# A change to a kernel

A Trainium2 kernel in raw Bass. Each change is traced through the code before it is run; then its result is given, and at the end why.

## The inputs

From the reference program:

~~~python
kernel_name = 'mk_seq_postln_d1_jaxref_r8_fb465f'
_drawn_inputs = setup_inputs
def setup_inputs(seed: int=0):
    np.random.seed(seed)
    _w = jnp.asarray
    def _L0_attn_setup():
        import jax, jax.numpy as jnp
        import numpy as np
        HEADS = 16
        DIM_HEAD = 64
        HEIGHT = 16
        KERNEL = 5
        DILATION = 1
        ALPHA = 32 ** 2
        def stable_softmax(t, axis=-1, alpha=ALPHA):
            t = t / alpha
            t = t - jax.lax.stop_gradient(jnp.max(t, axis=axis, keepdims=True))
            return jax.nn.softmax(t * alpha, axis=axis)
        key = jax.random.key(seed)
        ks = jax.random.split(key, 5)
        b, n, dim = (4, 4097, 128)
        inner = HEADS * DIM_HEAD
        x = jax.random.normal(ks[0], (b, n, dim), dtype=jnp.float32)
        w_qkv = jax.random.normal(ks[1], (dim, 3 * inner), dtype=jnp.float32) * dim ** (-0.5)
        w_out = jax.random.normal(ks[2], (inner, dim), dtype=jnp.float32) * inner ** (-0.5)
        b_out = jax.random.normal(ks[3], (dim,), dtype=jnp.float32) * 0.02
        w_th = jax.random.normal(ks[4], (HEADS, HEADS), dtype=jnp.float32) * HEADS ** (-0.5)
        return {'x': x, 'w_qkv': w_qkv, 'w_out': w_out, 'b_out': b_out, 'w_th': w_th}
    _L0_attn_in = _L0_attn_setup()
    def _L0_ffn_setup():
        import jax, jax.numpy as jnp
        import numpy as np
        EPS = 1e-08
        def _ternary_linear(x, w):
            alpha = jnp.mean(jnp.abs(w))
            w_t = jnp.sign(w) * (jnp.abs(w) > 0.5 * alpha).astype(w.dtype)
            w_q = w + jax.lax.stop_gradient(w_t - w)
            d = x.shape[-1]
            rms = jnp.sqrt(jnp.sum(x * x, axis=-1, keepdims=True)) / jnp.sqrt(jnp.asarray(d, x.dtype))
            x_norm = x / (rms + EPS)
            return jnp.einsum('bsd,fd->bsf', x_norm, w_q)
        key = jax.random.key(seed)
        k1, k2, k3 = jax.random.split(key, 3)
        d_model, d_ff = (128, 512)
        B, S = (4, 512)
        x = jax.random.normal(k1, (B, S, d_model), dtype=jnp.float32)
        w_up = jax.random.normal(k2, (d_ff, d_model), dtype=jnp.float32) * 0.02
        w_down = jax.random.normal(k3, (d_model, d_ff), dtype=jnp.float32) * 0.02
        return {'x': x, 'w_up': w_up, 'w_down': w_down}
    _L0_ffn_in = _L0_ffn_setup()
    _d = {'L0_attn_x': _L0_attn_in['x'], 'L0_attn_w_qkv': _L0_attn_in['w_qkv'], 'L0_attn_w_out': _L0_attn_in['w_out'], 'L0_attn_b_out': _L0_attn_in['b_out'], 'L0_attn_w_th': _L0_attn_in['w_th'], 'L0_ffn_w_up': _L0_ffn_in['w_up'], 'L0_ffn_w_down': _L0_ffn_in['w_down']}
    _x0 = _d['L0_attn_x']
    _d['L0_attn_x'] = jax.random.normal(jax.random.fold_in(jax.random.key(seed), 1), (2, 1024, 128), dtype=_x0.dtype)
    del _x0
    return _d
def setup_inputs(seed=0):
    import zlib
    import numpy as np
    out = dict(_drawn_inputs(seed))
    spreads = {}
    factors = {'L0_attn_b_out': 2.782}
    for name, (base, spread) in spreads.items():
        noise = np.random.default_rng([zlib.crc32(name.encode()), seed]).standard_normal(out[name].shape)
        drawn = base * np.exp(spread * noise) if base else spread * noise
        out[name] = jnp.asarray(drawn.astype(out[name].dtype))
    for name, factor in factors.items():
        out[name] = (out[name] * factor).astype(out[name].dtype)
    return out
~~~

## The kernel

This version passes the check below. Parts that the changes do not touch are left out, as marked.

~~~python
import concourse.bass as bass
from concourse import mybir
from contextlib import ExitStack
F32 = mybir.dt.float32
F32R = mybir.dt.float32r
BF16 = mybir.dt.bfloat16
ALU = mybir.AluOpType
ACT = mybir.ActivationFunctionType
AX = mybir.AxisListType
RADD = bass.bass_isa.ReduceOp.add
B, N, D = 2, 1024, 128
H, DH = 16, 64
# ... lines 13 to 15 left out
BLK = 16
SEG = BLK + 1
WIN = 3 * SEG - 1
PITCH = 64
IL = 8
ITER_TOK = 512
ITERS = B * N // ITER_TOK
IBLK = ITER_TOK // BLK
CHUNK = 256
CBLK = CHUNK // BLK
CPAIR = CBLK // 2
STEP_BLK = 4
SLOTS = IBLK // STEP_BLK
TILES = 2 * STEP_BLK
NEG = -float(2.0 ** 100)
LEAD = 2 * BLK
SCALE = float(DH) ** -0.5
EPS_LN, EPS_RMS = 1e-5, 1e-8
TPI = ITER_TOK // P
CT = CHUNK // P
# ... lines 36 to 42 stand in the diff
def attention_ffn(nc, x, w_qkv, w_out, b_out, w_th, w_up, w_down, out, pt_rows):
    ctx = ExitStack()
    with ctx:
        def sb(name, shape, dt=F32):
            return ctx.enter_context(nc.sbuf_tensor(name, shape, dt))
        def sem(name):
            return ctx.enter_context(nc.semaphore(name))
# ... lines 50 to 73 left out
        xw = [sb(f"xw{i}", [P, CPAIR, 2, P], F32R) for i in range(2)]
# ... lines 75 to 81 left out
        gT, gTh, gTl = [sb("gT", [P, FT, CHUNK])], [sb("gTh", [P, FT, CHUNK], F32R)], [sb("gTl", [P, FT, CHUNK], F32R)]
# ... lines 83 to 96 left out
        with ExitStack() as prep:
            def pb(name, shape, dt=F32):
                return prep.enter_context(nc.sbuf_tensor(name, shape, dt))
# ... lines 100 to 105 left out
            R = pb("R", [P, H, P])
# ... lines 107 to 109 left out
        with ExitStack() as last:
            high5 = last.enter_context(nc.sbuf_tensor("gTh5", [P, FT, CHUNK], F32R))
            low5 = last.enter_context(nc.sbuf_tensor("gTl5", [P, FT, CHUNK], F32R))
            gT.append(last.enter_context(nc.sbuf_tensor("gT6", [P, FT, CHUNK], F32)))
            gTh.append(last.enter_context(nc.sbuf_tensor("gTh6", [P, FT, CHUNK], F32R)))
            gTl.append(last.enter_context(nc.sbuf_tensor("gTl6", [P, FT, CHUNK], F32R)))
            gT.append(last.enter_context(nc.sbuf_tensor("gT5", [P, FT, CHUNK], F32)))
            gTh.append(high5)
            gTl.append(low5)
            gsq = last.enter_context(nc.sbuf_tensor("gsq", [P, FT, CHUNK], F32))
            for n in range(6, 8):
                x1n.append(last.enter_context(nc.sbuf_tensor(f"x1n{n}", [P, CT, P], F32)))
                y2.append(last.enter_context(nc.sbuf_tensor(f"y2_{n}", [P, CT, P], F32)))
        with ExitStack() as attention:
            def ab(name, shape, dt=F32):
                return attention.enter_context(nc.sbuf_tensor(name, shape, dt))
# ... lines 126 to 129 left out
            AT = ab("AT", [P, 2, 512], F32R)
# ... lines 131 to 135 left out
        bank = [ctx.enter_context(nc.psum_tensor(f"bank{i}", [P, 512], F32)) for i in range(8)]
        S_BANK, F_BANK, Y_BANK, T_BANK, C_BANK, O_BANK = 0, [1, 3], [2, 3], 4, [5, 6], 7
# ... lines 138 to 149 left out
        s_Y, s_Ye = sem("s_Y"), sem("s_Ye")
        s_S, s_max, s_sub, s_exp, s_sum, s_rec, s_norm = map(sem, (
            "s_S", "s_max", "s_sub", "s_exp", "s_sum", "s_rec", "s_norm"))
        s_T, s_ATh, s_ATl = map(sem, ("s_T", "s_ATh", "s_ATl"))
        s_C, s_CTh, s_CTl = map(sem, ("s_C", "s_CTh", "s_CTl"))
        s_O = sem("s_O")
        s_xr = [sem("s_xr"), sem("s_xr_last")]
        f_stage, f_aT, f_res, f_st, f_var, f_vin, f_roots, f_den, f_scales, f_ratio, f_x1n = map(sem, (
            "f_stage", "f_aT", "f_res", "f_st", "f_var", "f_vin", "f_roots", "f_den", "f_scales", "f_ratio", "f_x1n"))
        f_xT, f_xTh, f_xTl, f_up, f_gelu, f_gh, f_gl, f_sq, f_sum = map(sem, (
            "f_xT", "f_xTh", "f_xTl", "f_up", "f_gelu", "f_gh", "f_gl", "f_sq", "f_sum"))
# ... lines 161 to 180 left out
        def fill_no(kind, i):
            return next(n for n, f in enumerate(ALLF) if f[:2] == (kind, i)) + 1
# ... lines 183 to 193 left out
        def need(eng, semaphore, count):
            if count > 0:
                eng.wait_ge(semaphore, count)
        def pieces(I, par):
            n = 0
            for q in range(2):
                for a in range(3):
                    s0 = 1 + (I % 2) * ITER_TOK + par * CHUNK + BLK * (q + a - 2)
# ... lines 202 to 204 left out
        def landed(c):
            return 16 * sum(pieces(*divmod(d, 2)) for d in range(c + 1))
# ... lines 207 to 209 left out
            return 16 * sum(row_parts(m) for m in range(n + 1))
        def own(n):
            return n - 4 if n >= CHUNKS - 2 else n % 2
# ... lines 213 to 227 stand in the diff
        def at_bank(n):
            return bank[AT_BANK.get(n, F_BANK[1])]
        def xt_bank(n):
            return bank[XT_BANK.get(n, F_BANK[1])]
        def dn_bank(n):
# ... lines 233 to 244 stand in the diff
            return [8 * (i // 2) + i % 2 + 2 * k for k in range(4)]
        def pair(b):
            return heads(b // 2)[2 * (b % 2):2 * (b % 2) + 2]
# ... lines 248 to 250 left out
        def Y_out(b, chunk_par, h0):
            return Yb[chunk_par][:, :, IL * h0:IL * h0 + 2 * IL].rearrange("p t (h i) -> p h t i", i=IL)
        def ct_view(buf, sc, q):
# ... lines 254 to 260 stand in the diff
        @block.sync
        def _(sp):
            def wk_load(half):
# ... lines 264 to 278 left out
            def window(I, par):
                b = I // 2
                for q in range(2):
                    for a in range(3):
                        s0 = 1 + (I % 2) * ITER_TOK + par * CHUNK + BLK * (q + a - 2)
                        own = slice(64 * q + SEG * a, 64 * q + SEG * a + BLK)
                        if s0 < 1:
                            sp.dma_start(raw[own, 0, :], zrow[0:BLK, :]).then_inc(s_raw, 16)
                            first, last = 1, CPAIR
                        elif s0 + CHUNK > N:
                            rest = min(BLK, N - s0 - (CPAIR - 1) * 2 * BLK)
                            tail = s0 + (CPAIR - 1) * 2 * BLK
                            sp.dma_start(raw[own.start:own.start + rest, CPAIR - 1, :], x[b, tail:tail + rest, :]).then_inc(s_raw, 16)
                            if rest < BLK:
                                sp.dma_start(raw[own.stop - 1:own.stop, CPAIR - 1, :], x[b, 0:1, :]).then_inc(s_raw, 16)
                            first, last = 0, CPAIR - 1
                        else:
                            first, last = 0, CPAIR
                        src = x[b, s0 + 2 * BLK * first:s0 + 2 * BLK * last, :].rearrange("(m s) c -> s m c", s=2 * BLK)
                        sp.dma_start(raw[own, first:last, :], src[0:BLK]).then_inc(s_raw, 16)
                    if I % 2 == 0 and par == 0:
                        row = 64 * q + BLK
                        sp.dma_start(raw[row:row + SEG + 1:SEG, :, :],
# ... lines 302 to 363 left out
        def _(pool):
# ... lines 365 to 370 left out
            nc.gpsimd.memset(xT17[:, 0:3:2, 0:2, 0:BLK], 0.0).then_inc(s_zero, 1)
# ... lines 372 to 376 left out
            for r in range(2):
                for f in range(2):
                    own = m[0:IL, r, f, :, 2 * SEG:WIN]
                    nc.gpsimd.affine_select(out=own, in_=own, compare_op=ALU.is_ge, fill=NEG, base=IL * f,
                                            pattern=[[0, 2], [-1, BLK]], channel_multiplier=1).then_inc(s_mask, 1)
                    nc.gpsimd.memset(m[0:IL, r, f, :, 2 * SEG - 1:2 * SEG], NEG)
            for f in range(2):
                nc.gpsimd.memset(m[0:IL, 0, f, :, 0:BLK], NEG)
                nc.gpsimd.memset(m[0:IL, 0, f, 0, SEG:SEG + BLK], NEG).then_inc(s_mask, 1)
# ... lines 386 to 392 left out
            def rows_high(c):
                pool.wait_ge(s_raw, landed(c))
                need(pool, s_C, 8 * (c - 1))
                nc.gpsimd.tensor_copy(xw[c % 2][used, :, 0, :], raw[used, :, :]).then_inc(s_xwh, 1)
            def rows_low(c):
                pool.wait_ge(s_xwh, c + 1)
                nc.gpsimd.tensor_tensor(xw[c % 2][used, :, 1, :], raw[used, :, :], f32(xw[c % 2][used, :, 0, :]),
# ... lines 400 to 409 left out
            def variance_roots(n):
                pool.wait_ge(f_vin, n + 1)
                need(pool, f_ratio, n - 1)
                tt(roots[n % 2][:, :, :], var_in[n % 2][:, :, :], exps[:, 1, :].unsqueeze(1).broadcast_to([P, 2, CT]),
                   ALU.pow).then_inc(f_roots, 1)
            def hidden_low(n, t):
                pool.wait_ge(f_gh, 2 * n + t + 1)
                need(pool, f_dn, n)
                o = slice(2 * t, 2 * t + 2)
                tt(gTl[gset(n)][:, o, :], gT[gset(n)][:, o, :], f32(gTh[gset(n)][:, o, :]), ALU.subtract).then_inc(f_gl, 1)
            def hidden_root(n):
                pool.wait_ge(f_hss, n + 1)
                tt(hroot[:, :], hss[:, :], exps[:, 1, :], ALU.pow).then_inc(f_hroot, 1)
            def last_root(n):
                pool.wait_ge(f_var2, n + 1)
                need(pool, f_out, CT * (n - 1))
# ... lines 426 to 432 stand in the diff
                        hidden_root(n)
                normalise(s)
                for n, k in ffn(s):
                    if k == 0:
                        variance_roots(n)
                    if k == 6:
                        last_root(n)
                if s % 4 == 1 and s < STEPS - 4:
# ... lines 441 to 451 stand in the diff
            last_root(6)
            last_root(7)
        @block.scalar
        def _(act):
# ... lines 456 to 463 left out
            def fills(fs):
                for kind, i, bk, who in fs:
# ... lines 466 to 470 left out
                    elif kind == "w":
                        copy(wT[:, 4 * i:4 * i + 4, :], bank[bk][:, :].rearrange("p (t c) -> p t c", t=4)).then_inc(s_eva, 1)
                    elif kind == "g":
# ... lines 474 to 476 left out
                    elif kind == "p":
                        hs = heads(i)
                        copy(PT[:, hs[0]:hs[-1] + 1:2, :], bank[bk][:, :].rearrange("p (t c) -> p t c", t=4)).then_inc(s_eva, 1)
                    elif kind == "m":
                        o = Mh[:, :, 32 * i:32 * i + 32].rearrange("p h (a b) -> p a h b", b=IL)
                        copy(o, bank[bk][:, :].rearrange("p (a h b) -> p a h b", a=4, b=IL)).then_inc(s_eva, 1)
                    elif kind == "t" and i == 0:
                        copy(wuT[:, :], bank[bk][:, :]).then_inc(s_eva, 1)
                    elif kind == "t":
                        copy(wdT[:, :, :], bank[bk][:, :].rearrange("p (t c) -> p t c", t=4)).then_inc(s_eva, 1)
            fills(FILLS)
            for b in range(8):
                act.wait_ge(s_Y, b + 1)
                copy(Y_first(b), bank[Y_BANK[b % 2]][:, :].rearrange("p (h t i) -> p h t i", h=2, i=IL)).then_inc(s_Ye, 1)
                if b % 2 == 1:
                    fills(BETWEEN[b // 2])
                if b == 3:
                    act.wait_ge(s_evd, read_no("D", "x", 0))
                    copy(xT17[:, 0, 2:IBLK + 2, 0:BLK], bank[0][:, :].rearrange("p (u s) -> p u s", s=BLK))
                    copy(xT17[:, 1, 0:2, 0:BLK], bank[0][:, 512 - LEAD:512].rearrange("p (u s) -> p u s", s=BLK)).then_inc(s_keys, 1)
            def ct_hi(s):
                if s % 4 == 0:
                    need(act, s_O, s // 4 - 1)
# ... lines 500 to 502 left out
            def at_hi(s):
                act.wait_ge(s_T, s + 1)
                copy(AT[:, 0, :], bank[T_BANK][:, :]).then_inc(s_ATh, 1)
            def y_out(s, b):
                if s < STEPS - 4:
                    if s % 4 == 0 and b == 0:
                        need(act, s_S, s)
                    part = 8 + 2 * s + b
                    act.wait_ge(s_Y, part + 1)
                    copy(Y_out(b, part // 8 % 2, 2 * (part % 8)),
                         bank[y_bank(s, b)][:, :].rearrange("p (h t i) -> p h t i", h=2, i=IL)).then_inc(s_Ye, 1)
            def stage(n):
                need(act, f_aT, n)
                add_bias = lambda o, i: nc.scalar.activation(o, i, ACT.Identity, bias=b_sb[:, 0:1])
                if n % 4 < 3:
                    act.wait_ge(s_O, n + 1)
                    add_bias(attnS[:, :], bank[O_BANK][:, 0:CHUNK]).then_inc(f_stage, 1)
                else:
                    add_bias(attnS[:, CHUNK - 1:CHUNK], bosT[:, n // 4:n // 4 + 1])
                    act.wait_ge(s_O, n + 1)
                    add_bias(attnS[:, 0:CHUNK - 1], bank[O_BANK][:, 0:CHUNK - 1]).then_inc(f_stage, 1)
            def x1_hi(n):
                act.wait_ge(f_xT, n + 1)
                need(act, f_up, 2 * n)
                copy(x1Th[:, :], xt_bank(n)[:, 0:CHUNK]).then_inc(f_xTh, 1)
            def gelu(n, t):
                act.wait_ge(f_up, 2 * n + t + 1)
                if n < 5:
                    need(act, f_ss, n)
                elif n == 7:
                    act.wait_ge(f_gl, 10)
                nc.scalar.activation(gT[gset(n)][:, 2 * t:2 * t + 2, :], up_bank(n, t)[:, :].rearrange("p (f c) -> p f c", f=2),
                                     ACT.Gelu).then_inc(f_gelu, 1)
            def hidden_high(n, t):
                act.wait_ge(f_gelu, 2 * n + t + 1)
                need(act, f_dn, {5: 0, 6: 0, 7: 5}.get(n, n))
                o = slice(2 * t, 2 * t + 2)
                copy(gTh[gset(n)][:, o, :], gT[gset(n)][:, o, :]).then_inc(f_gh, 1)
# ... lines 541 to 551 stand in the diff
                act.wait_ge(f_dn, n + 1)
                need(act, f_back, n)
                copy(dS[:, :], dn_bank(n)[:, 0:CHUNK]).then_inc(f_dS, 1)
            def result(n):
                act.wait_ge(f_shift2, n + 1)
                for i in range(CT):
                    nc.scalar.activation(y2[own(n)][:, i, :], y2[own(n)][:, i, :], ACT.Identity, scale=rstd2[n % 2][:, i:i + 1],
                                         bias=shift2[n % 2][:, i:i + 1]).then_inc(f_out, 1)
            for s in range(STEPS):
                if s == LAG + 1:
                    act.wait_ge(s_pt, 32)
                if s == FIRST[0] - 1:
                    act.wait_ge(s_small, 32)
                if LAG < s <= TURN:
                    ct_hi(s - LAG - 1)
                if 0 < s < TURN:
                    y_out(s, 0)
                if LAG <= s <= TURN:
                    at_hi(s - LAG)
                if s == 0 or s == TURN:
                    y_out(s, 0)
                if s >= TURN:
                    ct_hi(s - 2)
                    at_hi(s - 1)
                if s > TURN:
                    y_out(s, 0)
# ... lines 578 to 591 stand in the diff
                    y_out(s, 1)
                if s < len(IN_STEP):
                    fills(IN_STEP[s])
                for n, k in ffn(s):
# ... lines 596 to 635 stand in the diff
            x1_hi(7)
            down_out(6)
            gelu(7, 0)
            hidden_high(7, 0)
            gelu(7, 1)
            hidden_high(7, 1)
# ... lines 642 to 648 stand in the diff
            flat = out.rearrange("b n c -> (b n) c")
            t0 = B * N - P + 1
            act.dma_start(flat[t0:t0 + 112, :], y2[own(7)][0:112, 1, :]).then_inc(f_store[own(7)], 16)
# ... lines 652 to 654 left out
        def _(dve):
# ... lines 656 to 658 left out
            def fills(fs):
                for kind, i, bk, who in fs:
# ... lines 661 to 663 left out
                    if kind == "x":
                        dve.wait_ge(s_eva, read_no("A", kind, i))
                        if i > 0:
                            v.tensor_copy(xT17[:, i, 2:IBLK + 2, 0:BLK], bank[bk][:, :].rearrange("p (u s) -> p u s", s=BLK))
                        if i == 2:
                            v.tensor_copy(xT17[:, i + 1, 0:2, 0:BLK],
                                          bank[bk][:, 512 - LEAD:512].rearrange("p (u s) -> p u s", s=BLK))
                        elif i % 2 == 1:
                            v.tensor_copy(xT17[:, i - 1:i + 1, :, BLK],
# ... lines 673 to 675 left out
                    elif kind == "w":
                        v.tensor_copy(wT[:, 4 * i:4 * i + 4, :], bank[bk][:, :].rearrange("p (t c) -> p t c", t=4)).then_inc(s_evd, 1)
                    elif kind == "g":
# ... lines 679 to 684 left out
                    elif kind == "p":
                        hs = heads(i)
                        v.tensor_copy(PT[:, hs[0]:hs[-1] + 1:2, :], bank[bk][:, :].rearrange("p (t c) -> p t c", t=4)).then_inc(s_evd, 1)
                    elif kind == "m":
# ... lines 689 to 694 left out
                    elif kind == "a":
# ... lines 696 to 699 left out
                    elif kind == "v0":
                        v.tensor_copy(v0T[:, :], bank[bk][:, 0:16]).then_inc(s_evd, 1)
                    elif kind == "bos":
# ... lines 703 to 724 left out
            def ct_lo(s):
                for q in range(2):
                    dve.wait_ge(s_CTh, 2 * s + 1 + q)
                    v.tensor_tensor(ct_view(CTl[s // 4 % 2], s % 4, q), c_view(s, q),
                                    ct_view(f32(CTh[s // 4 % 2][:, :, :]), s % 4, q), ALU.subtract).then_inc(s_CTl, 1)
# ... lines 730 to 733 left out
            def shift(s):
# ... lines 735 to 739 left out
                v.tensor_tensor(E[k][:, :, 0:WIN], scores, mx[k][:, :].unsqueeze(2).broadcast_to([P, TILES, WIN]),
                                ALU.subtract).then_inc(s_sub, 1)
# ... lines 742 to 747 left out
            def residual(n):
                dve.wait_ge(f_aT, n + 1)
                dve.wait_ge(s_xr[n == 7], rows_done(n) if n < 7 else 16 * row_parts(n))
                need(dve, f_x1n, CT * n)
                v.tensor_tensor(res[:, :, :], at_bank(n)[:, 0:CHUNK].rearrange("p (t c) -> p t c", t=CT),
                                xr[n == 7][:, :, :], ALU.add).then_inc(f_res, 1)
                dve.wait_ge(f_res, n + 1)
                for i in range(CT):
                    v.bn_stats(st[:, i, :], res[:, i, :]).then_inc(f_st, 1)
                dve.wait_ge(f_st, CT * (n + 1))
                for i in range(CT):
                    v.bn_aggr(mv[n % 2][:, i, :], st[:, i, :]).then_inc(f_var, 1)
                dve.wait_ge(f_var, CT * (n + 1))
                need(dve, f_roots, n - 1)
                v.tensor_tensor(var_in[n % 2][:, :, :], mv[n % 2][:, :, 1].unsqueeze(1).broadcast_to([P, 2, CT]), eps_ln[:, :, :],
                                ALU.add).then_inc(f_vin, 1)
# ... lines 764 to 777 left out
            def x1_lo(n):
                dve.wait_ge(f_xTh, n + 1)
                v.tensor_tensor(x1Tl[:, :], xt_bank(n)[:, 0:CHUNK], f32(x1Th[:, :]), ALU.subtract).then_inc(f_xTl, 1)
            def hidden_high(n, t):
                dve.wait_ge(f_gelu, 2 * n + t + 1)
                need(dve, f_dn, n)
                o = slice(2 * t, 2 * t + 2)
                v.tensor_copy(gTh[gset(n)][:, o, :], gT[gset(n)][:, o, :]).then_inc(f_gh, 1)
            def hidden_low(n, t):
                dve.wait_ge(f_gh, 2 * n + t + 1)
                need(dve, f_dn, {5: 0, 6: 0, 7: 5}.get(n, n))
                o = slice(2 * t, 2 * t + 2)
                v.tensor_tensor(gTl[gset(n)][:, o, :], gT[gset(n)][:, o, :], f32(gTh[gset(n)][:, o, :]), ALU.subtract).then_inc(f_gl, 1)
            def hidden_sum(n):
                dve.wait_ge(f_ss, n + 1)
                need(dve, f_hroot, n)
                v.tensor_scalar(hss[:, :], ss_bank(n)[:, CHUNK:CHUNK + CT], 1.0 / FF, None, ALU.mult).then_inc(f_hss, 1)
            def second_sum(n):
                dve.wait_ge(f_hroot, n + 1)
                dve.wait_ge(f_back, n + 1)
                dve.wait_ge(f_ratio, n + 1)
                v.scalar_tensor_tensor(out=weight[:, :], in0=hroot[:, :], scalar=EPS_RMS, in1=ratio[:, n % 4, :],
                                       op0=ALU.add, op1=ALU.mult).then_inc(f_weight, 1)
                v.tensor_scalar(hden[:, :], hroot[:, :], EPS_RMS, None, ALU.add).then_inc(f_hden, 1)
                dve.wait_ge(f_weight, n + 1)
                need(dve, f_store[own(n)], stored(n) - 16 * row_parts(n))
                for i in range(CT):
                    v.scalar_tensor_tensor(out=y2[own(n)][:, i:i + 1, :], in0=x1n[own(n)][:, i:i + 1, :],
                                           scalar=weight[:, i:i + 1], in1=dn_bank(n)[:, P * i:P * i + P].unsqueeze(1),
                                           op0=ALU.mult, op1=ALU.add).then_inc(f_y2, 1)
                dve.wait_ge(f_hden, n + 1)
                v.scalar_tensor_tensor(out=floor[:, :], in0=hden[:, :], scalar=EPS_LN, in1=hden[:, :],
                                       op0=ALU.mult, op1=ALU.mult).then_inc(f_floor, 1)
            def second_norm(n):
                for i in range(CT):
                    dve.wait_ge(f_y2, CT * n + 1 + i)
                    v.bn_stats(st2[:, i, :], y2[own(n)][:, i, :]).then_inc(f_st2, 1)
                dve.wait_ge(f_st2, CT * (n + 1))
                for i in range(CT):
                    v.bn_aggr(mv2[n % 2][:, i, :], st2[:, i, :]).then_inc(f_agg2, 1)
                dve.wait_ge(f_agg2, CT * (n + 1))
                need(dve, f_rstd2, n)
                dve.wait_ge(f_floor, n + 1)
                v.tensor_tensor(var2[:, :], mv2[n % 2][:, :, 1], floor[:, :], ALU.add).then_inc(f_var2, 1)
            def result_shift(n):
                dve.wait_ge(f_rstd2, n + 1)
                need(dve, f_out, CT * (n - 1))
                v.scalar_tensor_tensor(out=shift2[n % 2][:, :], in0=mv2[n % 2][:, :, 0], scalar=-1.0, in1=rstd2[n % 2][:, :],
                                       op0=ALU.mult, op1=ALU.mult).then_inc(f_shift2, 1)
            def result(n):
                dve.wait_ge(f_rstd2, n + 1)
                for i in range(CT):
                    v.tensor_scalar(y2[own(n)][:, i, :], y2[own(n)][:, i, :], mv2[n % 2][:, i, 0:1], rstd2[n % 2][:, i:i + 1],
                                    ALU.subtract, ALU.mult).then_inc(f_out7, 1)
            dve.wait_ge(s_eps, 1)
            for s in range(STEPS):
                for n, k in ffn(s):
                    if k == 2:
                        x1_lo(n)
                if s == LAG + 1:
                    dve.wait_ge(s_pt, 32)
                if LAG < s <= TURN:
                    ct_lo(s - LAG - 1)
                if LAG <= s <= TURN:
                    at_lo(s - LAG)
                if s > TURN:
                    ct_lo(s - 2)
                shift(s)
                if s == TURN:
                    ct_lo(s - 2)
                for n, k in ffn(s):
                    if k == 5:
                        dve.wait_ge(f_back, n + 1)
                        hidden_sum(n)
                if s >= TURN:
                    at_lo(s - 1)
                for n, k in ffn(s):
# ... lines 855 to 867 stand in the diff
                if s < 2:
                    absolute_sum(s)
                if s == 2:
                    below(0)
                if s == 3:
                    ternary(0)
                if 4 <= s < O_LAG:
# ... lines 875 to 881 stand in the diff
                if s < 2:
                    fills(IN_STEP[s])
                if s == 2:
# ... lines 885 to 887 left out
                    ternary(1)
                if s == 4:
                    fills(IN_STEP[4][:1])
# ... lines 891 to 932 stand in the diff
            result(7)
        @block.tensor
        def _(pe):
            mm = nc.tensor.matmul
            def split3(o, wh, wl, rh, rl, start=True, stop=True, **k):
                mm(o, wh, rh, start=start, stop=False, **k)
                mm(o, wh, rl, start=False, stop=False, **k)
                return mm(o, wl, rh, start=False, stop=stop, **k)
            def y_part(bk, chunk_cols, hs):
                for n, h in enumerate(hs):
                    ins = split3(bank[bk][:, CHUNK * n:CHUNK * (n + 1)], Gh[:, h, :], Gl[:, h, :],
                                 xTh[:, chunk_cols], xTl[:, chunk_cols])
                ins.then_inc(s_Y, 1)
            def fills(fs):
                for kind, i, bk, who in fs:
# ... lines 948 to 952 left out
                    if kind == "x":
                        pe.wait_ge(s_xq[i], 64 if i % 2 else 16)
                        for k in range(4):
                            ins = nc.tensor.transpose(bnk[:, P * k:P * k + P], xq[:, 4 * i + k, :], ident[:, :])
                    elif kind == "w":
# ... lines 958 to 961 left out
                        for k in range(4):
                            c = P * (4 * (i % 2) + k)
                            ins = nc.tensor.transpose(bnk[:, P * k:P * k + P], w_sb[i // 2][:, c:c + P], ident[:, :])
                    elif kind == "g":
                        pe.wait_ge(s_eva, read_no("A", "w", i // 2))
                        pe.wait_ge(s_evd, read_no("D", "w", 2 + i // 2))
                        for k in range(4):
                            h, lo, hi = heads(i - 1)[k] // 2, slice(0, DH), slice(DH, P)
                            pair = mm(even[:, P * k:P * k + P], wT[lo, h, :], wT[lo, 8 + h, :], start=True, stop=True)
                            ins = mm(bnk[:, P * k:P * k + P], wT[hi, h, :], wT[hi, 8 + h, :], start=True, stop=True)
                        pair.then_inc(s_fill, 1)
                    elif kind == "p":
# ... lines 974 to 977 left out
                        for k in range(4):
                            h, lo, hi = heads(i - 1)[k] // 2, slice(0, DH), slice(DH, P)
                            pair = mm(even[:, P * k:P * k + P], wo_p[lo, h, :, :].rearrange("p a b -> p (a b)"),
                                      wT[lo, 16 + h, :], start=True, stop=True)
                            ins = mm(bnk[:, P * k:P * k + P], wo_p[hi, h, :, :].rearrange("p a b -> p (a b)"),
                                     wT[hi, 16 + h, :], start=True, stop=True)
                        pair.then_inc(s_fill, 1)
                    elif kind == "m":
# ... lines 986 to 988 left out
                        for k in range(4):
                            ins = mm(bnk[:, P * k:P * k + P], R[:, 4 * i + k, :], kron[:, :], start=True, stop=True)
                    elif kind == "t":
                        pe.wait_ge(s_tern, 2)
                        for k in range(4):
                            ins = nc.tensor.transpose(bnk[:, P * k:P * k + P], w_ff[:, i, P * k:P * k + P], ident[:, :])
                    elif kind == "a":
                        pe.wait_ge(s_asum, 2)
                        pe.wait_ge(s_ones, 1)
                        ins = mm(bnk[:, 0:2], ones[:, :], tsum[:, 0:2], start=True, stop=True)
                    elif kind == "v0":
                        pe.wait_ge(s_x0T, 16 * B)
                        for k in range(8):
                            for lo in range(0, P, 32):
                                c = P * k + lo
                                ins = mm(bnk[lo:lo + 32, 2 * k:2 * k + 2], w_sb[2][:, c:c + 32], x0T[:, :],
                                         start=True, stop=True)
                    elif kind == "bos":
                        pe.wait_ge(s_evd, read_no("D", "v0", 0))
                        for k in range(8):
                            for lo in range(0, P, 32):
                                ins = mm(bnk[lo:lo + 32, 0:2], wo_sb[:, k, lo:lo + 32], v0T[:, 2 * k:2 * k + 2],
                                         start=(k == 0), stop=(k == 7), skip_group_check=True)
                    ins.then_inc(s_fill, 1)
# ... lines 1013 to 1016 left out
            for b in range(8):
# ... lines 1018 to 1020 left out
                if b >= 2:
                    pe.wait_ge(s_Ye, b - 1)
# ... lines 1023 to 1030 left out
            def transposes(s):
                pe.wait_ge(s_norm, s + 1)
                need(pe, s_ATl, s)
                for r in range(2):
                    for f in range(2):
                        o = bank[T_BANK][:, 256 * r:256 * r + 256].rearrange("p (h s) -> p h s", s=BLK)
                        k = 4 * r + 2 * f
                        ins = nc.tensor.transpose(o[:, :, IL * f:IL * f + IL],
                                                  E[s % 2][:, k:k + 2, :].rearrange("p t w -> p (t w)"), ident[:, :])
                ins.then_inc(s_T, 1)
            def scores(s, sums=()):
                need(pe, s_sub, s)
                if s % 4 == 0:
                    pe.wait_ge(s_Ye, 2 * s + 8)
                j, I = s % SLOTS, s // SLOTS
                for tile in range(TILES):
# ... lines 1047 to 1050 left out
                    for lo in range(0, P, 32):
                        mm(bank[S_BANK][lo:lo + 32, WIN * tile:WIN * tile + WIN], Yb[s // 4 % 2][:, ytile, lo:lo + 32], keys,
                           start=(tile == 0), stop=False, skip_group_check=True)
                for n in sums:
                    pe.wait_ge(f_dS, n + 1)
                    square_sum(n)
                if s % (2 * SLOTS) == 0:
                    ins = mm(bank[S_BANK][:, 0:TILES * WIN], sel[:, :], mask[:, :], start=False, stop=True, skip_group_check=True)
                else:
                    late = slice(2 * SEG - 1, WIN)
                    ins = mm(bank[S_BANK][:, 0:TILES * WIN].rearrange("p (t w) -> p t w", w=WIN)[:, :, late], sel[:, :],
                             mask[:, :].rearrange("p (t w) -> p t w", w=WIN)[:, :, late],
                             start=False, stop=True, skip_group_check=True)
# ... lines 1064 to 1073 stand in the diff
                    m, col = 2 * (s % 4) + r, slice(256 * r, 256 * r + 256)
                    for n, (a, c) in enumerate(((0, 0), (1, 0), (0, 1))):
# ... lines 1076 to 1082 stand in the diff
            def o_part(n, p):
                if p == 0:
                    pe.wait_ge(s_CTl, 8 * (n + 1))
                    need(pe, f_stage, n)
                for h in range(4 * p, 4 * p + 4):
                    ins = split3(bank[O_BANK][:, 0:CHUNK], Mh[:, h, :], Ml[:, h, :], CTh[n % 2][:, h, :], CTl[n % 2][:, h, :],
                                 start=(h == 0), stop=(h == H - 1))
                if p == 3:
# ... lines 1091 to 1100 stand in the diff
            def x1_T(n):
                pe.wait_ge(f_x1n, CT * (n + 1))
                for i in range(CT):
# ... lines 1104 to 1115 stand in the diff
                    w = wuT[:, P * (2 * t + f):P * (2 * t + f) + P]
                    mm(o, w, x1Th[:, :], start=True, stop=False)
                    ins = mm(o, w, x1Tl[:, :], start=False, stop=True)
                ins.then_inc(f_up, 1)
            def down(n):
                o = dn_bank(n)[:, 0:CHUNK]
                for k in range(FT):
                    pe.wait_ge(f_gl, 2 * n + k // 2 + 1)
                    mm(o, wdT[:, k, :], gTh[gset(n)][:, k, :], start=(k == 0), stop=False)
                    ins = mm(o, wdT[:, k, :], gTl[gset(n)][:, k, :], start=False, stop=(k == FT - 1))
                ins.then_inc(f_dn, 1)
            def down_back(n):
                pe.wait_ge(f_dS, n + 1)
                for i in range(CT):
                    ins = nc.tensor.transpose(dn_bank(n)[:, P * i:P * i + P], dS[:, P * i:P * i + P], ident[:, :])
                ins.then_inc(f_back, 1)
            def square_sum(n):
                pe.wait_ge(f_sum, 2 * n + 2)
                need(pe, f_hss, n)
                for i in range(CT):
                    for t in range(FT):
                        for lo in range(0, P, 32):
                            ins = mm(ss_bank(n)[lo:lo + 32, CHUNK + i:CHUNK + i + 1],
                                     squared(n)[:, t, P * i + lo:P * i + lo + 32], ones[:, 0:1],
                                     start=(t == 0), stop=(t == FT - 1), skip_group_check=True)
                ins.then_inc(f_ss, 1)
            def keep_busy(bk, count):
                for i in range(count):
                    mm(bank[bk][:, 0:CHUNK], wuT[:, 0:P], wuT[:, 0:CHUNK], start=True, stop=True)
            def queries(s, b):
                if s < STEPS - 4:
                    pe.wait_ge(s_Ye, 8 + 2 * s + b - (s == 0))
                    c = (s // 4 + 1) % 6
                    y_part(y_bank(s, b), slice(c * CHUNK, c * CHUNK + CHUNK), (4 * (s % 4) + 2 * b, 4 * (s % 4) + 2 * b + 1))
            for s in range(STEPS):
                if 0 < s < TURN:
# ... lines 1152 to 1155 left out
                if LAG <= s <= TURN:
                    transposes(s - LAG)
                if s > TURN:
                    c_part(s - 2)
                scores(s, [n for n, k in ffn(s) if k == 5])
                if s > TURN:
                    transposes(s - 1)
                if s == FIRST[0]:
                    pe.wait_ge(s_evd, read_no("D", "x", 3))
                    pe.wait_ge(s_eva, read_no("A", "t", 1))
                for n, k in ffn(s):
                    if k == 5:
# ... lines 1168 to 1174 stand in the diff
                    queries(s, 0)
                if s == TURN:
                    c_part(s - 2)
                    transposes(s - 1)
                    pe.wait_ge(s_eva, read_no("A", "m", 3))
                    pe.wait_ge(s_evd, read_no("D", "m", 3))
# ... lines 1181 to 1187 stand in the diff
                    if k == 1:
                        x1_T(n)
                if s < len(IN_STEP):
# ... lines 1191 to 1227 stand in the diff
_INS = ["L0_attn_x", "L0_attn_w_qkv", "L0_attn_w_out", "L0_attn_b_out", "L0_attn_w_th", "L0_ffn_w_up", "L0_ffn_w_down"]
def kernel(**inputs):
    import numpy as np
# ... lines 1231 to 1234 left out
    for name in _INS:
        a = np.ascontiguousarray(inputs[name])
        arrays[f"in_{name}"] = a
        args.append(nc.dram_tensor(f"in_{name}", a.shape, mybir.dt.from_np(a.dtype), kind="ExternalInput").ap())
# ... lines 1239 to 1243 left out
~~~

## The check

Each version is built for the chip and then run in the instruction-level simulator with its race detector on. The run must end, and the outputs must be finite and agree with the reference within bounds. A version can fail by a data race, a semaphore race, a deadlock, NaN or inf, wrong values, a read of memory that it has not written, or a refusal by the build. The simulator fills memory that was never written with NaN and refuses most reads of bytes that still belong to an earlier tile.

## Change 1, to the kernel above

~~~diff
--- before.py
+++ after.py
@@ -36,7 +36,7 @@
 CHUNKS = B * N // CHUNK
 STEPS = CHUNKS * 4
 LAG = 2
-O_LAG = 7
+O_LAG = 6
 TURN = 7
 NT = B * N // P
 FT = FF // P
@@ -213,15 +213,16 @@
         def stored(n):
             return 16 * sum(row_parts(m) for m in range(n + 1) if own(m) == own(n))
         def o_parts(s):
-            if s < 28:
-                return [divmod(s - O_LAG, 4)] if s >= O_LAG else []
-            return {28: [(5, 1), (5, 2)], 29: [(5, 3)], 30: [(6, 0)], 31: []}[s]
-        FIRST = [11 + 4 * n for n in range(5)] + [30]
+            if s < TURN:
+                return []
+            early = {7: [(0, 0), (0, 1)], 31: [(6, 1), (6, 2)]}
+            return early.get(s, [divmod(s - O_LAG, 4)])
+        FIRST = [10 + 4 * n for n in range(6)]
         def ffn(s):
-            return [(n, s - first) for n, first in enumerate(FIRST) if -1 <= s - first < (9, 9, 9, 9, 5, 1)[n]]
-        UP_BANK = {5: (0, 2), 6: (0, 2), 7: (6, 5)}
+            return [(n, s - first) for n, first in enumerate(FIRST) if -1 <= s - first < (9, 9, 9, 9, 6, 1)[n]]
+        UP_BANK = {5: (1, 0), 6: (2, 0), 7: (6, 5)}
         AT_BANK = {7: 5}
-        XT_BANK = {5: 4, 7: 5}
+        XT_BANK = {5: 2, 7: 5}
         DN_BANK = {5: 4, 6: 3, 7: 0}
         def up_bank(n, t):
             return bank[UP_BANK.get(n, F_BANK)[t]]
@@ -233,12 +234,10 @@
             return bank[DN_BANK.get(n, F_BANK[0])]
         def ss_bank(n):
             return bank[O_BANK] if n >= 5 else dn_bank(n)
-        def c_bank(s, q):
-            return bank[(0, 2)[q] if s == 31 else C_BANK[q]]
         def y_bank(s, b):
             return Y_BANK[b if s == 0 else 0]
         def squared(n):
-            return gT[0] if n < 4 else gT[2] if n % 2 else gsq
+            return gT[0] if n < 5 else gT[2] if n % 2 else gsq
         def gset(n):
             return {5: 2, 6: 1}.get(n, 0)
         def heads(i):
@@ -254,7 +253,7 @@
             v = buf[:, :, :].rearrange("p h (r q s) -> p h r q s", q=2, s=BLK)
             return v[:, :, 2 * sc:2 * sc + 2, q, :].rearrange("p h r s -> p r h s")
         def c_view(s, q):
-            return c_bank(s, q)[:, :].rearrange("p (r h s) -> p r h s", r=2, s=BLK)
+            return bank[C_BANK[q]][:, :].rearrange("p (r h s) -> p r h s", r=2, s=BLK)
         def f32(ap):
             return ap.bitcast(F32)
         block = ctx.enter_context(nc.Block())
@@ -426,7 +425,7 @@
                 tt(rstd2[n % 2][:, :], var2[:, :], exps[:, 0, :], ALU.pow).then_inc(f_rstd2, 1)
             for s in range(STEPS):
                 for n, k in ffn(s):
-                    if k == 4 and n < 4:
+                    if k == 4:
                         hidden_low(n, 0)
                         hidden_low(n, 1)
                     if k == 5:
@@ -441,11 +440,10 @@
                     rows_high((s + 3) // 4)
                 if s % 4 == 0 and s > 0:
                     rows_low(s // 4)
+            last_root(4)
             variance_roots(6)
             variance_roots(7)
-            hidden_root(4)
             hidden_root(5)
-            last_root(4)
             hidden_root(6)
             last_root(5)
             hidden_root(7)
@@ -541,11 +539,11 @@
             def squares(n, t):
                 act.wait_ge(f_gelu, 2 * n + t + 1)
                 o = slice(2 * t, 2 * t + 2)
-                if n < 4:
+                if n < 5:
                     act.wait_ge(f_gl, 2 * n + t + 1)
                 elif n == 5:
                     act.wait_ge(f_gl, 12)
-                elif n > 5:
+                elif n > 6:
                     act.wait_ge(f_ss, n - 1)
                 nc.scalar.activation(squared(n)[:, o, :], gT[gset(n)][:, o, :], ACT.Square).then_inc(f_sum, 1)
             def down_out(n):
@@ -578,14 +576,14 @@
                 if s < TURN:
                     y_out(s, 1)
                 for n, k in ffn(s):
-                    if k == 4 and n < 4:
+                    if k == 4:
                         squares(n, 0)
                         squares(n, 1)
                 e = E[s % 2][:, :, 0:WIN]
                 act.wait_ge(s_sub, s + 1)
                 nc.scalar.activation(e, e, ACT.Exp).then_inc(s_exp, 1)
                 for n, k in ffn(s):
-                    if k == 2 and n < 4:
+                    if k == 2:
                         gelu(n, 0)
                         gelu(n, 1)
                 if s >= TURN:
@@ -596,40 +594,33 @@
                     if k == -1:
                         stage(n)
                 for n, k in ffn(s):
-                    if k == 4 and n < 4:
+                    if k == 4:
                         down_out(n)
                     if k == 1:
                         x1_hi(n)
-                    if k == 3 and n < 4:
+                    if k == 3:
                         hidden_high(n, 0)
                         hidden_high(n, 1)
-                    if k == 8 and n < 3:
+                    if k == 8:
                         result(n)
+            x1_hi(5)
             ct_hi(30)
             at_hi(31)
-            gelu(4, 0)
+            stage(6)
             ct_hi(31)
-            gelu(4, 1)
-            x1_hi(5)
-            stage(6)
-            hidden_high(4, 0)
-            hidden_high(4, 1)
-            squares(4, 0)
-            squares(4, 1)
             gelu(5, 0)
             gelu(5, 1)
             hidden_high(5, 0)
             hidden_high(5, 1)
-            result(3)
             x1_hi(6)
+            result(4)
             squares(5, 0)
             stage(7)
+            squares(5, 1)
             gelu(6, 0)
             gelu(6, 1)
             hidden_high(6, 0)
             hidden_high(6, 1)
-            down_out(4)
-            squares(5, 1)
             down_out(5)
             squares(6, 0)
             squares(6, 1)
@@ -642,7 +633,6 @@
             squares(7, 0)
             squares(7, 1)
             down_out(7)
-            result(4)
             result(5)
             result(6)
             act.wait_ge(f_out7, 2)
@@ -855,13 +845,6 @@
                     if k == 1:
                         input_scale(n)
                         up_input(n)
-                for n, k in ffn(s):
-                    if k == 5 and n == 3:
-                        second_sum(n)
-                    if k == 6 and n == 3:
-                        second_norm(n)
-                    if k == 0 and n == 5:
-                        residual(n)
                 if s == STEPS - 1:
                     input_scale(5)
                     up_input(5)
@@ -875,7 +858,7 @@
                     fills(IN_STEP[s - 1][-1:])
                 total(s)
                 for n, k in ffn(s):
-                    if k == 5 and n < 3:
+                    if k == 5:
                         second_sum(n)
                     if k == 7:
                         result_shift(n)
@@ -891,42 +874,38 @@
                 if s == 6:
                     fills(IN_STEP[6][-1:])
                 for n, k in ffn(s):
-                    if k == 0 and n < 5:
+                    if k == 0:
                         residual(n)
-                    if k == 6 and n < 3:
+                    if k == 6:
                         second_norm(n)
+            x1_lo(5)
             ct_lo(30)
             at_lo(31)
+            second_norm(4)
             ct_lo(31)
-            x1_lo(5)
             residual(6)
-            hidden_low(4, 0)
-            hidden_low(4, 1)
+            result_shift(4)
+            hidden_low(5, 0)
             input_scale(6)
             up_input(6)
-            hidden_low(5, 0)
             hidden_low(5, 1)
             x1_lo(6)
             residual(7)
             hidden_low(6, 0)
             hidden_low(6, 1)
             input_scale(7)
-            hidden_sum(4)
             up_input(7)
-            second_sum(4)
+            hidden_sum(5)
             x1_lo(7)
-            hidden_sum(5)
-            second_norm(4)
             second_sum(5)
+            second_norm(5)
             hidden_sum(6)
             hidden_low(7, 0)
-            second_norm(5)
             hidden_low(7, 1)
-            result_shift(4)
             second_sum(6)
+            result_shift(5)
             hidden_sum(7)
             second_norm(6)
-            result_shift(5)
             second_sum(7)
             second_norm(7)
             result_shift(6)
@@ -1064,10 +1043,7 @@
                 ins.then_inc(s_S, 1)
             def c_part(s):
                 pe.wait_ge(s_ATl, s + 1)
-                need(pe, s_CTl, 2 * s if s < 31 else 0)
-                if s == 31:
-                    pe.wait_ge(s_sub, STEPS)
-                    pe.wait_ge(s_Ye, 64)
+                need(pe, s_CTl, 2 * s)
                 if s % 4 == 0:
                     pe.wait_ge(s_xwl, s // 4 + 1)
                 for r in range(2):
@@ -1076,7 +1052,7 @@
                         ins = []
                         for q in range(2):
                             row = slice(64 * q, 64 * q + WIN)
-                            ins.append(mm(c_bank(s, q)[:, col], xw[s // 4 % 2][row, m, c, :], AT[row, a, col],
+                            ins.append(mm(bank[C_BANK[q]][:, col], xw[s // 4 % 2][row, m, c, :], AT[row, a, col],
                                           start=(n == 0), stop=(n == 2)))
                 for i in ins:
                     i.then_inc(s_C, 1)
@@ -1091,10 +1067,8 @@
                     ins.then_inc(s_O, 1)
             def attn_back(n):
                 pe.wait_ge(f_stage, n + 1)
-                if n < 5:
+                if n < 6:
                     need(pe, f_gelu, 2 * n)
-                elif n == 6:
-                    pe.wait_ge(f_gelu, 10)
                 for i in range(CT):
                     ins = nc.tensor.transpose(at_bank(n)[:, P * i:P * i + P], attnS[:, P * i:P * i + P], ident[:, :])
                 ins.then_inc(f_aT, 1)
@@ -1104,12 +1078,10 @@
                     ins = nc.tensor.transpose(xt_bank(n)[:, P * i:P * i + P], x1n[own(n)][:, i, :], ident[:, :])
                 ins.then_inc(f_xT, 1)
             def up(n, t):
-                if n < 5 and t == 0:
+                if n < 6 and t == 0:
                     need(pe, f_y2, CT * n)
-                if n == 4 and t == 1:
-                    pe.wait_ge(f_res, 6)
-                if n == 6:
-                    pe.wait_ge(f_gelu, 11 + t)
+                if n == 6 and t == 1:
+                    pe.wait_ge(f_gelu, 12)
                 pe.wait_ge(f_xTl, n + 1)
                 for f in range(2):
                     o = up_bank(n, t)[:, CHUNK * f:CHUNK * f + CHUNK]
@@ -1168,7 +1140,7 @@
                         down_back(n)
                     if k == 0:
                         attn_back(n)
-                    if k == 2 and n < 4 or k == 4 and n == 4:
+                    if k == 2:
                         up(n, 0)
                         up(n, 1)
                 if s == 0 or s >= TURN:
@@ -1181,7 +1153,7 @@
                 for part in o_parts(s):
                     o_part(*part)
                 for n, k in ffn(s):
-                    if k == 4 and n < 4:
+                    if k == 4:
                         down(n)
                 queries(s, 1)
                 for n, k in ffn(s):
@@ -1191,37 +1163,35 @@
                     fills(IN_STEP[s])
                 if LAG <= s < TURN:
                     c_part(s - LAG)
+            x1_T(5)
             c_part(30)
             transposes(31)
-            o_part(6, 1)
-            o_part(6, 2)
+            o_part(6, 3)
             c_part(31)
-            x1_T(5)
-            o_part(6, 3)
+            up(5, 0)
+            up(5, 1)
             attn_back(6)
             o_part(7, 0)
-            up(5, 0)
-            up(5, 1)
             o_part(7, 1)
             o_part(7, 2)
             x1_T(6)
             o_part(7, 3)
             up(6, 0)
             up(6, 1)
+            down(5)
             attn_back(7)
-            down(4)
-            down(5)
-            down_back(4)
-            square_sum(4)
+            down_back(5)
+            square_sum(5)
+            keep_busy(4, 4)
             down(6)
-            down_back(5)
+            square_sum(6)
+            keep_busy(4, 4)
             x1_T(7)
-            square_sum(5)
             down_back(6)
+            keep_busy(4, 6)
             up(7, 0)
             up(7, 1)
-            square_sum(6)
-            keep_busy(2, 5)
+            keep_busy(4, 16)
             down(7)
             square_sum(7)
             down_back(7)
~~~

### Trace

1. Hunks in order.
- O_LAG 7 to 6; `o_parts`, `FIRST`, `ffn` ranges are rescheduled.
- Bank maps: UP_BANK 5:(1,0), 6:(2,0); XT_BANK 5:2. DN_BANK stays 5:4, 6:3, 7:0.
- `c_bank` is removed, so c_part(31) uses banks 5, 6. `squared(4)` becomes gT[0].
- Pool: hidden_low(4) moves into the loop, along with hidden_root(4); last_root(4) follows the loop.
- Act: chunk 4 moves into the loop; the tail is reordered; the `squares` waits change.
- DVE: the special chunk 3 block goes; the tail is reordered.
- PE: `c_part`, `attn_back`, `up` waits and the tail order change; `keep_busy` uses bank 4.

2. Schedule. FIRST = 10, 14, 18, 22, 26, 30. Chunk 4 has k up to 5 (range end 6), so s=25..31. Chunk 5 has k=-1 at 29, k=0 at 30; `s - first < 1` excludes s=31. Chunk 3 starts at 22, k=8 at 30. Chunk 4: k=0 at 26, k=5 at 31. k=6 and later are absent, matching the tail's second_norm(4), result_shift(4), result(4), last_root(4).

3. o_parts. s=7 gives (0,0),(0,1); s=8 divmod(2,4)=(0,2); s=9 (0,3); s=10 (1,0); s=30 (6,0); s=31 (6,1),(6,2); tail (6,3). Every part occurs once. o_part(n,0) at s=4n+6 needs s_CTl 8(n+1): 4n+4 groups of CT. For n=1 at s=10, it needs c parts 0..7 finished. In the loop `if s > TURN: c_part(s - 2)`, so s=10 issued c_part(8), and 0..7 precede. ct_lo(7) on DVE runs at s=9. For n=0 at s=7: c_part(3) is needed; `LAG <= s < TURN: c_part(s - LAG)` gave c 0..4 by s=6, and c_part(5) at s=7. DVE ct_lo(3) comes at s=6 (`s-LAG-1`). Satisfied without a cycle. At s=7, the old code started (0,0) here too.

4. Is Mh ready for o parts 0 and 1 at s=7? `pe.wait_ge(s_eva, read_no("A", "m", 3))` stands at s == TURN before the parts. For o_part(0,0) this covers all m fills. Whether the later split Ml has its own wait lies in cut lines; the s==TURN waits on both D and A are printed.

5. attn staging. stage(n) at k=-1, s=4n+9, after o_part(n,3) at s=4n+9: `act.wait_ge(s_O, n + 1)`. PE at s=9 issues o_part(0,3) within the step, and Act's stage(0) follows exp(9). o_part(1,0) at s=10 does `need(pe, f_stage, 1)`; stage(0)'s signal for n=0 came from s=9. On PE at s=10, attn_back(0) precedes and waits f_stage 1. No cycle: Act's s=9 work depends on PE s=9. b_sb is ready: `s_small` is awaited at `s == FIRST[0] - 1`, now s=9, before stage(0) in that step.

6. ternary weights. up(0) now at s=12; `if s == FIRST[0]` PE waits s_eva "t",1. If fills for "t" on PE are issued after s=10, this deadlocks. IN_STEP is in cut lines; its use is `if s < len(IN_STEP): fills(IN_STEP[s])`. DVE handles `IN_STEP[6][-1:]` as the last special case at s=6, and ternary(0) and ternary(1) at s=3. FIRST 11 to 10 therefore seems beyond the fills; the printed uses stop at 6.

7. Steady state, one chunk: k=-1 stage; k=0 attn_back, residual, variance_roots; k=1 x1_T, x1_hi, input_scale/up_input; k=2 x1_lo (DVE start), up, gelu; k=3 hidden_high; k=4 hidden_low Pool, squares Act, down, down_out; k=5 down_back, square_sum, hidden_sum, hidden_root, second_sum; k=6 second_norm, last_root; k=7 result_shift; k=8 result. Same pattern as chunks 0..2 before, with the same 4-step spacing. Chunk 3 now uses it too. In the first kernel `need(pe, f_y2, CT * n)` in up(n,0) protected bank 1: up(n+1) at k=2 of n+1 is k=6 of n, after second_sum at k=5. Fine.

8. Y relation to banks 2, 3, 1 in steady state. F_BANK [1,3]; y_bank is 2 after s=0. With DN_BANK default bank 1, at_bank and xt_bank default bank 3. Chunk 4 at 3: attn_back(4) at s=26, x1_T(4) s=27, up(4,1) s=28. up(4,1) writes bank 3 after `f_xTl` 5, which implies x1_hi and x1_lo finished. Chunk 4's removed `f_res` 6 wait guarded residual(5) against the old order up(4) at k=4; now up(4) is at s=28 and attn_back(5) at s=30 with `need(pe, f_gelu, 10)` which covers both halves' reads. Closed by `if n < 6: need(pe, f_gelu, 2 * n)`.

9. Chunk 4 Act waits: gelu(4): `n < 5: need(act, f_ss, 4)`, square_sum(3) at k=5 of 3, s=27. gelu(4) at s=28. Good. `squared(4)` = gT[0], in place: squares(4) waits f_gl 9, 10, so the low and high reads of gT[0] are over. hidden_low(4) on Pool waits f_gh and `need(f_dn, 4)`. Act hidden_high(4): f_dn 4. Good. square_sum(4) at s=31 reads gT[0] with `f_sum` 10.

10. square_sum(4) target: ss_bank(4) = dn_bank(4) = bank 1 columns 256, 257, issued inside scores with `f_dS` 5. In scores(31) the call is `for n in sums: pe.wait_ge(f_dS, n+1)`; down_out(4) is on Act at s=30 (k=4). Then down_back(4) writes bank 1 columns 0..255. hidden_sum(4): DVE waits f_back 5 then f_ss, so bank 1 is quiet on PE. This is the guard against collision. Next bank 1 writer: up(5,0) after `need(pe, f_y2, 10)`: second_sum(4) reads done, and hidden_sum precedes in DVE's FIFO with f_hroot dependence. second_sum(4) is at s=31 in DVE. Closed.

11. up(5,1) writes bank 0. Last scores(31) in bank 0 is read by max and shift(31): up(5) comes after c_part(31), which waits s_ATl 32, which follows norm, exp, sub of step 31. Closed. xT(5) in bank 2: Y was last evacuated as queries stop at s=27; x1_T(5) waits f_x1n 12. y_out(27,1) on Act precedes stage(5) in Act order (s=29), and stage(5)→f_stage→attn_back(5)→…→x1_T(5). ScalarE is FIFO and f_stage fires after; Y writes complete in PE order. Closed.

12. Does Act reach x1_hi(5)? It waits f_xT 6: PE x1_T(5) needs input_scale/up_input(5), DVE at `s == STEPS-1`, residual(5) at s=30 (k=0), variance_roots(5) Pool s=30. attn_back(5) bank 3 needs f_gelu 10 from gelu(4) at s=28. Good. x1Th overwrite: `need(act, f_up, 10)`, up(4) issued at 28. x1_lo(5) writes x1Tl: f_xTh 6 implies f_up 10.

13. PE tail trip. c_part(30): needs ATl 31 (at_lo(30) at DVE s=31), s_CTl 60, from ct_lo(29) at s=31. Act ct_hi(30) waits s_C. transposes(31): s_norm 32, s_ATl 31. o_part(6,3) waits nothing new beyond the earlier parts. c_part(31): `s_CTl, 62` from ct_lo(30), and ATl 32 from at_lo(31). DVE order x1_lo(5), ct_lo(30), at_lo(31), second_norm(4), ct_lo(31). second_norm(4) needs f_y2 10, f_floor 5 and rstd2(3). last_root(3) at s=28 on Pool. ct_lo(31) needs CTh from Act ct_hi(31), behind stage(6): f_aT 6 and s_O 7. f_aT 6 comes from attn_back(5), s_O 7 from o_part(6,3). Good.

14. O bank 7: ss_bank(5) = bank 7 columns 256, 257, while o uses 0..255. square_sum(5) after o_part(7,3) on PE. Does it race with stage(7) reading bank 7? attn_back(7) waits f_stage 8 before, on PE. Closed. square_sum(6) writes the same columns: `need(pe, f_hss, 6)` waits hidden_sum(5). square_sum(6)'s write is thus ordered; hidden_sum(6) waits f_ss 7. For 7, f_hss 7. Closed.

15. attn_back(6): default at bank 3, no wait on n=6. Earlier bank 3 readers: residual(5) read at_bank(5); x1_T(5) downstream of it closes. Chunk 5's up no longer uses 3. residual(6) reads bank 3; next writer x1_T(6) in bank 3 waits f_x1n 14, after residual(6). up(6,0) uses bank 2, (6,1) bank 0. Bank 2 readers: x1_hi(5), x1_lo(5): up(6) waits f_xTl 7, DVE x1_lo(6) is later in order than x1_lo(5), and f_xTl 6 was already awaited in up(5). Bank 0 readers: gelu(5,1): `f_gelu, 12`. Closed.

16. down(5) writes bank 4. Bank 4 held T; transposes(31) read by at_hi(31), at_lo(31); c_part(31) waited ATl 32. Closed. keep_busy(4,4) after down_back(5) and square_sum(5): it writes bank 4 columns 0..255. Reader of bank 4: down_out(5) (Act, dS) precedes down_back(5). But down_back(5) leaves its transposed result in bank 4 for second_sum(5), `in1=dn_bank(n)[:, P * i:P * i + P]`. dn_bank(5) = bank[4].

17. Does anything order the keep_busy writes after second_sum(5)? PE sequence: `down_back(5)`, `square_sum(5)`, `keep_busy(4, 4)`. keep_busy contains only `mm(...)`, no wait. second_sum(5) waits f_hroot 6, which needs hidden_sum(5), which needs f_ss 6, raised by square_sum(5) just before keep_busy. So PE can overwrite columns 0..255 of bank 4 before DVE reads them. Is dn_bank altered by cut lines? It prints `return bank[DN_BANK.get(n, F_BANK[0])]`, DN_BANK `5: 4`. Lines 232 and 233 are `def dn_bank(n):` and that return, consecutive. down_back(n) writes `dn_bank(n)[:, P*i:P*i+P]`, columns 0..255, exactly keep_busy's `bank[bk][:, 0:CHUNK]`.

18. Could PE be held? keep_busy has no wait; down(6) follows with f_gl waits. So y2 for chunk 5 is built from wuT products, and DVE's read is unordered with the write, and later batches (6 and 16) too. The race detector meets a PE write and a DVE read of the same bytes with nothing ordering them: second_sum(5) versus keep_busy. For the second group, square_sum(6) waits f_hss 6, which precedes second_sum(5) in DVE order, so it gives no order either.

19. Remaining places. DN 6 = bank 3: down(6) after attn_back(7)? at_bank(7)=5; bank 3's x1_T(6) readers are closed by f_xTl 7. gT sets: squares(6) without a wait beyond its f_gelu one writes gsq; squares(5) writes gT[2] in place after `f_gl, 12`; squares(7) writes gT[2] after f_ss 7, covering square_sum(5). up(7) banks 6, 5 versus at/xt(7) on bank 5: f_xTl 8 closes both halves. c banks 5, 6 read by ct_lo(31), whose completion o_part(7,0) awaits.

20. Weighing. The schedule, deadlock and other bank handovers close on printed lines. The keep_busy move to bank 4 destroys down_back(5)'s result before second_sum(5) reads it, and no semaphore orders the two. Wrong values would follow as well, but the unordered PSUM write against a VectorE read is met first by the race detector. The forecast is a data race in bank 4.

Verdict before the run: it fails with a data race (chance of passing: 4 in 100).

### Result

The version deadlocked.

~~~text
DeadlockException: Deadlock detected!
simulate(): machine quiescent with 24 timeline(s) still parked — deadlock:
  core 0 I-105: parked on SemWait { wait: SyncWait { sync_type: semaphore, id: 135, ant_name: Some("s_xw_low"), wait_mode: sem_ge_imm, wait_value: Some(3), wait_reg: None }, receive_overhead_ns: 0 }
  core 0 I-1282: parked on SemWait { wait: SyncWait { sync_type: semaphore, id: 150, ant_name: Some("s_CTh"), wait_mode: sem_ge_imm, wait_value: Some(13), wait_reg: None }, receive_overhead_ns: 7 }
  core 0 I-265: parked on SemWait { wait: SyncWait { sync_type: semaphore, id: 144, ant_name: Some("s_rec"), wait_mode: sem_ge_imm, wait_value: Some(9), wait_reg: None }, receive_overhead_ns: 35 }
[cut]
~~~

## Trying a fix

The cut message names waits, not owners. `s_CTh` 13 belongs to VectorE's `ct_lo(6)` at step 8, `s_rec` 9 likely to the softmax of step 8 and `s_xw_low` 3 likely to an input load. TensorE has issued `transposes(6)`, since VectorE passed `at_lo(6)`, but not `c_part(6)`. Between them stands `pe.wait_ge(s_evd, read_no("D", "m", 3))`. VectorE's `if 4 <= s < O_LAG:` runs the last fill of `IN_STEP[s - 1]`; `O_LAG = 6` drops step 6, so the last fill of `IN_STEP[5]` never runs and `s_evd` likely stays short. The repair must restore steps 4 to 6 without moving `o_parts`: `TURN` is still 7. The race of steps 16 to 18 remains behind it: `keep_busy` needs a dead bank. Bank 1 is last read by `gelu(5, 0)`, covered by the `f_gelu` 12 wait in `up(6, 1)`.

~~~diff
--- before.py
+++ after.py
@@ -855,5 +855,5 @@
                 if s == 3:
                     ternary(0)
-                if 4 <= s < O_LAG:
+                if 4 <= s < TURN:
                     fills(IN_STEP[s - 1][-1:])
                 total(s)
@@ -1183,14 +1183,14 @@
             down_back(5)
             square_sum(5)
-            keep_busy(4, 4)
+            keep_busy(1, 4)
             down(6)
             square_sum(6)
-            keep_busy(4, 4)
+            keep_busy(1, 4)
             x1_T(7)
             down_back(6)
-            keep_busy(4, 6)
+            keep_busy(1, 6)
             up(7, 0)
             up(7, 1)
-            keep_busy(4, 16)
+            keep_busy(1, 16)
             down(7)
             square_sum(7)
~~~

VectorE again evacuates the `IN_STEP[5]` fill at step 6, so the `s_evd` wait before `o_part(0, 0)` can pass. The idle matmuls no longer touch `down_back(5)`'s result, and no later chunk uses bank 1. The main risk is a further fault in the reordered tail that the early deadlock hid, above all reuse of memory shared by the `last` and `attention` buffers, or a wait in left-out lines that assumed the old schedule. The printed handovers close. Chance of passing: 73 in 100.

The patched version passed the check.

The pass confirms the two repairs together: no deadlock and no race remain in the simulator, though the patched version was not run on a chip. No run tested either repair alone. The count of `s_evd` and the owners of `s_rec` and `s_xw_low` rest on guesses at left-out lines. The patch cures both faults, adds no wait and gives up nothing. A wait for `f_y2` 12 could keep only the groups of 6 and 16 on bank 4. Before either group of 4 it would deadlock: VectorE runs `second_sum(5)` after `x1_lo(7)`, which needs `x1_T(7)`, and TensorE issues that after both of those groups.

## Why change 1 failed

A wait for an increment that no instruction issues never ends; that rule comes from the code. Before the change `O_LAG` and `TURN` were both 7, so the bound covered s = 6.

A chip would hang too. The Trainium skill's page on debugging hangs lists unsatisfiable semaphore waits as a cause.

The second fault has its own rule: a PSUM result must stay until its reader is done. Filler on bank 2, which no down result uses, kept it before.

The trace in hindsight. Step 6 went wrong. It saw that fills might not match the new timing, then closed on "seems" from `fills(IN_STEP[6][-1:])` and `ternary(0)`. It skipped `if 4 <= s < O_LAG:`, printed in the kernel, whose body `fills(IN_STEP[s - 1][-1:])` stands as diff context. Step 1 noted `O_LAG` 7 to 6, but its uses outside `o_parts` were never listed; trying s = 6 gives 6 < 6, false. Step 4 cited the PE waits on s_eva and s_evd without counting whether every DVE fill still runs. Step 20's statement that deadlock closes on printed lines was false.

The second fault, in steps 16 to 18, stands on the code: `keep_busy(4, 4)` follows `down_back(5)` in PE order, and nothing orders it after `second_sum(5)` reads bank 4. The deadlock came first, so no run showed that fault. Steps 18 and 20 were still wrong that no order exists for the first two groups: both `keep_busy(4, 4)` calls precede `x1_T(7)` on PE, and DVE runs `x1_lo(7)`, which depends on it through `f_xTh`, before `second_sum(5)`. Those writes are ordered before the read and give wrong values; only the groups of 6 and 16 are unordered with it. The patched version does not have the fault: its calls use bank 1. Ranking it as met first was wrong, since the stop at step 7 of the loop precedes the tail.

Two details that did not change the outcome were also false: step 19's f_ss 7 is f_ss 6, since `squares(7)` waits `n - 1`, and step 15's "no longer uses 3" is wrong, since chunk 5's `UP_BANK` was (0, 2) before the change.

To carry over. When a schedule constant such as `O_LAG` changes, find every condition and loop bound that uses it on every engine, and enumerate the trips before and after, counting the semaphore increments of any trip that disappears.
